# A change to a kernel

A Trainium2 kernel in raw Bass. Each change is traced through the code before it is run; then its result is given, and at the end why.

## The inputs

From the reference program:

~~~python
kernel_name = 'mk_decoder_postln_d2_seqx_r4_4818c7'
~~~

The reference program's inputs, by name, type and shape:

~~~text
x: float32 [32, 128, 256]
ctx_1024: float32 [32, 128, 256]
L0_attn_Wg: float32 [256, 256]
L0_attn_bg: float32 [256]
L0_attn_Wv: float32 [256, 256]
L0_attn_bv: float32 [256]
L0_attn_Wo: float32 [256, 256]
L0_attn_bo: float32 [256]
L0_xattn_Wq: float32 [256, 256]
L0_xattn_bq: float32 [256]
L0_xattn_Wk: float32 [256, 256]
L0_xattn_bk: float32 [256]
L0_xattn_Wv: float32 [256, 256]
L0_xattn_bv: float32 [256]
L0_xattn_Wo: float32 [256, 256]
L0_xattn_bo: float32 [256]
L0_ffn_w_int8: int32 [256, 256]
L0_ffn_weight_scale: float32 []
L0_ffn_bias: float32 [256]
L1_attn_ln_w: float32 [256]
L1_attn_ln_b: float32 [256]
L1_attn_v_w: float32 [512, 256]
L1_attn_v_b: float32 [512]
L1_attn_mx_w: float32 [1152, 256]
L1_attn_mx_b: float32 [1152]
L1_attn_h_w: float32 [256, 512]
L1_attn_h_b: float32 [256]
L1_attn_qk_gamma: float32 [2, 128]
L1_attn_qk_beta: float32 [2, 128]
L1_attn_ema_delta: float32 [256, 16, 1]
L1_attn_ema_alpha: float32 [256, 16, 1]
L1_attn_ema_beta: float32 [256, 16, 1]
L1_attn_ema_gamma: float32 [256, 16]
L1_attn_ema_omega: float32 [256]
L1_attn_rb_alpha: float32 [1, 128]
L1_attn_rb_beta: float32 [1, 128]
L1_xattn_Wq: float32 [1024, 256]
L1_xattn_bq: float32 [1024]
L1_xattn_Wk: float32 [1024, 256]
L1_xattn_bk: float32 [1024]
L1_xattn_Wv: float32 [1024, 256]
L1_xattn_bv: float32 [1024]
L1_xattn_Wo: float32 [256, 1024]
L1_xattn_bo: float32 [256]
L1_ffn_router_w: float32 [8, 256]
L1_ffn_w1: float32 [8, 256, 1024]
L1_ffn_w2: float32 [8, 1024, 256]
~~~

## The kernel

This version passes the check below. Parts that the changes do not touch are left out, as marked.

~~~python
import math
from contextlib import ExitStack
import numpy as np
import concourse.bass as bass
from concourse import mybir
F32 = mybir.dt.float32
BF16 = mybir.dt.bfloat16
I32 = mybir.dt.int32
U32 = mybir.dt.uint32
ALU = mybir.AluOpType
ACT = mybir.ActivationFunctionType
AX = mybir.AxisListType
P = 128
B, S, D = 32, 128, 256
TILES = B * S // P
H = 16
HALF = H // 2
HD = D // H
LN_EPS = 1e-5
def pipeline(eng, rounds, unroll, steps, depth=2):
# ... lines 21 to 35 left out
def item_done(eng, sem, n, inc=1):
    eng.wait_ge(sem, (n + 1) * inc)
def slot_free(eng, sem, n, depth, inc=1):
    if type(n) is int and n < depth:
        return
    eng.wait_ge(sem, (n + (1 - depth)) * inc)
class Kit:
    def __init__(self, nc, stack, name):
        self.nc, self.stack, self.name, self.sems = nc, stack, name, []
    def sb(self, name, shape, dt=F32):
        return self.stack.enter_context(self.nc.sbuf_tensor(f"{self.name}_{name}", shape, dt))
    def ps(self, name, shape, dt=F32):
        return self.stack.enter_context(self.nc.psum_tensor(f"{self.name}_{name}", shape, dt))
    def sem(self, name):
        handle = self.stack.enter_context(self.nc.semaphore(f"{self.name}_{name}"))
        self.sems.append(handle.num)
        return handle
# ... lines 53 to 58 left out
            def _(sp):
                for first, last in zip(firsts, lasts):
                    sp.sem_clear(range(first, last + 1))
def bcast(row, n=P):
    return row.partition_broadcast(n)
# ... lines 64 to 76 left out
        kit = Kit(nc, stack, "l0a")
# ... lines 78 to 81 left out
        ln = kit.sb("ln", [P, TILES, H])
# ... lines 83 to 87 left out
        kit = Kit(nc, stack, "l0ap")
        w = kit.sb("w", [P, 2, 2 * D])
        bias = kit.sb("bias", [P, 2 * D])
        x = kit.sb("x", [P, 2, D])
        xt = kit.sb("xt", [P, 2, D])
        sq = kit.sb("sq", [P, 2, D])
        inv = kit.sb("inv", [P, TILES, H])
        lo = kit.sb("lo", [P, TILES, H])
        ps_t = [kit.ps(f"ps_t{u}", [P, D]) for u in range(2)]
        ps_gv = [kit.ps(f"ps_gv{u}", [P, 2 * D]) for u in range(2)]
        w_loaded, b_loaded, made = kit.sem("w_loaded"), kit.sem("b_loaded"), kit.sem("ident_made")
        x_loaded = [kit.sem(f"x_loaded{u}") for u in range(2)]
# ... lines 100 to 105 left out
            def _(sp):
                sp.dma_start(w[:, :, :], wgv.rearrange("(k p) n -> p k n", p=P)).then_inc(w_loaded, 16)
                sp.dma_start(bias[:, :], bcast(bgv)).then_inc(b_loaded, 16)
                def load(k, u):
                    slot_free(sp, xt_ready, 2 * k + u, 2)
                    sp.dma_start(x[:, u, :], x_in[2 * k + u, :, :]).then_inc(x_loaded[u], 16)
                pipeline(sp, TILES // 2, 2, [(0, load)])
# ... lines 113 to 157 left out
                def sum_squares(k, u):
                    n = 2 * k + u
                    item_done(dve, squared, n)
                    dve.tensor_reduce(n2[:, n, :], sq[:, u, :].rearrange("p (h d) -> p h d", h=H),
                                      AX.X, ALU.add).then_inc(summed, 1)
# ... lines 163 to 180 left out
        kit = Kit(nc, stack, "l0ah")
# ... lines 182 to 199 left out
        st = kit.sb("st", [P, 2, 6, HALF])
# ... lines 201 to 364 left out
                def store(k, u):
                    item_done(sp, normalised, 2 * k + u)
                    sp.dma_start(att_out[k, :, u * P:(u + 1) * P], o[:, u, :, :].rearrange("p h d -> p (h d)")).then_inc(o_stored[u], 16)
# ... lines 368 to 373 left out
        self.stats = kit.sb("ln_stats", [P, 2, 6])
        self.mv = kit.sb("ln_mv", [P, 2, 2])
        self.ve = kit.sb("ln_ve", [P, 2, 1])
        self.rstd = kit.sb("ln_rstd", [P, 2, 1])
        self.half = kit.sb("ln_half", [P, 1])
        self.spare = kit.sb("ln_spare", [P, 1])
        self.eps = kit.sb("ln_eps", [P, 1])
        self.half_set = kit.sem("ln_half_set")
        self.stats_done, self.mv_done = kit.sem("ln_stats_done"), kit.sem("ln_mv_done")
        self.ve_done, self.rstd_done = kit.sem("ln_ve_done"), kit.sem("ln_rstd_done")
    def preset(self, pool):
        pool.memset(self.half[:, :], -0.5).then_inc(self.half_set, 1)
        pool.memset(self.eps[:, :], LN_EPS).then_inc(self.half_set, 1)
        pool.wait_ge(self.half_set, 2)
# ... lines 388 to 394 left out
    def root(self, pool, n, u, normed):
        item_done(pool, self.mv_done, n)
        pool.tensor_tensor(self.ve[:, u, :], self.mv[:, u, 1:2], self.eps[:, :], ALU.add).then_inc(self.ve_done, 1)
        item_done(pool, self.ve_done, n)
        slot_free(pool, normed, n, 2)
        pool.tensor_tensor(self.rstd[:, u, :], self.ve[:, u, :], self.half[:, :], ALU.pow).then_inc(self.rstd_done, 1)
    def apply(self, dve, out, r, n, u, normed):
        item_done(dve, self.rstd_done, n)
        dve.tensor_scalar(out, r, self.mv[:, u, 0:1], self.rstd[:, u, :], ALU.subtract, ALU.mult).then_inc(normed, 1)
def attention_output(nc, name, att, w, bo, x_in, x_out):
    feats = att.shape[2]
    chunks = feats // P
    with ExitStack() as stack:
        kit = Kit(nc, stack, name)
        ident = kit.sb("ident", [P, P])
        wo = kit.sb("wo", [P, chunks, D])
        bias = kit.sb("bias", [P, D])
        a = kit.sb("a", [P, 2, feats])
        at = kit.sb("at", [P, 2, feats])
        x = kit.sb("x", [P, 2, D])
        xb = kit.sb("xb", [P, 2, D])
        r = kit.sb("r", [P, 2, D])
        y = kit.sb("y", [P, 2, D])
        ps_t = [kit.ps(f"ps_t{u}", [P, feats]) for u in range(2)]
        ps_y = [kit.ps(f"ps_y{u}", [P, D]) for u in range(2)]
        w_loaded, b_loaded, made = kit.sem("w_loaded"), kit.sem("b_loaded"), kit.sem("ident_made")
        a_loaded = [kit.sem(f"a_loaded{u}") for u in range(2)]
        x_loaded = [kit.sem(f"x_loaded{u}") for u in range(2)]
        stored = [kit.sem(f"stored{u}") for u in range(2)]
        transposed, at_copied, projected = kit.sem("transposed"), kit.sem("at_copied"), kit.sem("projected")
        x_biased, residual_done, normed = kit.sem("x_biased"), kit.sem("residual_done"), kit.sem("normed")
        norm = NormSteps(kit)
        with nc.Block() as block:
# ... lines 428 to 431 left out
                def load(k, u):
                    n = 2 * k + u
                    slot_free(sp, transposed, n, 2)
                    sp.dma_start(a[:, u, :], att[n, :, :]).then_inc(a_loaded[u], 16)
                    slot_free(sp, x_biased, n, 2)
                    sp.dma_start(x[:, u, :], x_in[n, :, :]).then_inc(x_loaded[u], 16)
# ... lines 438 to 466 left out
                def store(k, u):
                    n = 2 * k + u
                    item_done(act, normed, n)
                    act.dma_start(x_out[n, :, :], y[:, u, :]).then_inc(stored[u], 16)
# ... lines 471 to 478 left out
                def bias_x(k, u):
                    n = 2 * k + u
                    item_done(pool, x_loaded[u], k, 16)
                    slot_free(pool, residual_done, n, 2)
                    pool.tensor_tensor(xb[:, u, :], x[:, u, :], bias[:, :], ALU.add).then_inc(x_biased, 1)
                def root(k, u):
                    norm.root(pool, 2 * k + u, u, normed)
                pipeline(pool, TILES // 2, 2, [(1, root), (0, bias_x)])
            @block.vector
            def _(dve):
# ... lines 489 to 496 left out
                def apply(k, u):
                    n = 2 * k + u
                    slot_free(dve, stored[u], k, 1, 16)
                    norm.apply(dve, y[:, u, :], r[:, u, :], n, u, normed)
                pipeline(dve, TILES // 2, 2, [(0, residual), (1, apply)])
        kit.clear_semaphores()
def l0_xattn(nc, x_in, ctx, wq, wk, wv, bq, bk, bv, att_out):
    with ExitStack() as stack:
        kit = Kit(nc, stack, "l0x")
        ident = kit.sb("ident", [P, P])
        identb = kit.sb("identb", [P, P], BF16)
# ... lines 508 to 520 left out
        st = kit.sb("st", [P, 2, 2, HALF])
        o = kit.sb("o", [P, 2, HALF, HD])
        ps_t = kit.ps("ps_t", [P, 4, P])
# ... lines 524 to 535 left out
        with nc.Block() as block:
# ... lines 537 to 547 left out
            def _(sp):
# ... lines 549 to 556 left out
                def load(k, b):
                    for c, src in enumerate((x_in, ctx)):
                        slot_free(sp, xct_ready, k, 2)
                        sp.dma_start(xc[:, b, c, :], src[k, :, :]).then_inc(xc_loaded[c][b], 16)
                def store(n, k, b, u):
                    item_done(sp, normalised, n)
                    sp.dma_start(att_out[k, :, u * P:(u + 1) * P],
                                 o[:, u, :, :].rearrange("p h d -> p (h d)")).then_inc(o_stored[u], 16)
# ... lines 565 to 568 left out
            def _(pe):
# ... lines 570 to 618 left out
                def apply(n, k, b, u):
# ... lines 620 to 632 left out
            def _(act):
# ... lines 634 to 637 left out
                def copy_xct(k, b):
                    item_done(act, xct_ready, k)
                    slot_free(act, v_projected, k, 2)
                    act.activation(xct[:, b, :, :].rearrange("p a n -> p (a n)"),
                                   ps_t[:, :, :].rearrange("p a n -> p (a n)"), ACT.Copy).then_inc(xct_copied, 1)
                def exponentials(n, k, b, u):
                    item_done(act, shifted, n)
                    slot_free(act, high_transposed, n, 2)
                    act.activation(e[:, u, :, :], sx[:, u, :, :], ACT.Exp, scale=HD ** -0.5).then_inc(exped, 1)
                def copy_et(n, k, b, u):
                    item_done(act, low_transposed, n)
                    slot_free(act, applied, n, 2)
                    act.activation(et[:, u, 0:4, :], ps_e[:, :, :], ACT.Copy).then_inc(et_low_copied, 1)
                pipeline(act, TILES // 2, 4, [(2, per_unit(copy_et)), (0, per_tile(copy_xct)), (1, per_unit(exponentials))])
            @block.vector
            def _(dve):
# ... lines 654 to 662 left out
                def add_kv(k, b):
# ... lines 664 to 666 left out
                    dve.tensor_tensor(va[:, b, :, 0:HD], ps_t[:, 0:2, :].rearrange("p a (h d) -> p (a h) d", d=HD),
                                      b_v[:, :].rearrange("p (h d) -> p h d", d=HD), ALU.add).then_inc(v_biased, 1)
                def shift(n, k, b, u):
                    item_done(dve, scored, n)
                    dve.tensor_reduce(st[:, u, 0, :], ps_s[:, :, 0:2, :], AX.X, ALU.max).then_inc(maxed, 1)
                    item_done(dve, maxed, n)
                    slot_free(dve, exped, n, 2)
                    dve.tensor_tensor(sx[:, u, :, :].rearrange("p (r g) j -> p r g j", g=2), ps_s[:, :, 0:2, :],
                                      st[:, u, 0, :].rearrange("p (r g) -> p r g", g=2).unsqueeze(3).to_broadcast([P, 4, 2, P]),
                                      ALU.subtract).then_inc(shifted, 1)
# ... lines 677 to 680 left out
                def normalise(n, k, b, u):
                    item_done(dve, applied, n)
                    po = ps_o[:, 0:HALF * (HD + 1)].rearrange("p (h d) -> p h d", d=HD + 1)
                    dve.reciprocal(st[:, u, 1, :], po[:, :, HD]).then_inc(rowsum_inv, 1)
                    item_done(dve, rowsum_inv, n)
                    slot_free(dve, o_stored[u], k, 1, 16)
                    dve.tensor_tensor(o[:, u, :, :], po[:, :, 0:HD], spread(st[:, u, 1, :], HD), ALU.mult).then_inc(normalised, 1)
# ... lines 688 to 695 stand in the diff
        identb = kit.sb("identb", [P, P], BF16)
# ... lines 697 to 905 stand in the diff
        kit = Kit(nc, stack, "mc")
        prm = kit.sb("prm", [P, 3, 2, NE])
        gm = kit.sb("gm", [P, 2, NE])
        om = kit.sb("om", [P, 2])
        pa = kit.sb("pa", [P, 2, 2, NE])
        q = kit.sb("q", [P, 3, 2, NE])
        cf = kit.sb("cf", [P, 2, 2, NE])
# ... lines 913 to 921 left out
        ps = [kit.ps(f"ps{i}", [P, 4, BM]) for i in range(2)]
        names = ("loaded", "x_loaded", "sig_done", "pa_done", "q_done", "log_done", "coef_done", "lag_set", "arg_done",
                 "exp_done", "prod_done", "k_done", "pad_zeroed", "pad_done", "pad_stored", "t_zeroed", "t_loaded",
                 "convolved", "activated", "stored")
        (loaded, x_loaded, sig_done, pa_done, q_done, log_done, coef_done, lag_set, arg_done,
         exp_done, prod_done, k_done, pad_zeroed, pad_done, pad_stored, t_zeroed, t_loaded,
         convolved, activated, stored) = (kit.sem(n) for n in names)
        with nc.Block() as block:
            @block.sync
            def _(sp):
# ... lines 932 to 935 left out
                for g in range(G):
                    sp.dma_start(xg[L * g:L * g + L, :, :], xn[:, :, CH * g:CH * g + CH]).then_inc(x_loaded, 16)
# ... lines 938 to 947 left out
                for g in range(G):
                    sp.dma_start(mx_out[:, :, CH * g:CH * g + CH], o[L * g:L * g + L, :, :]).then_inc(stored, 16)
                sp.wait_ge(stored, 16 * G)
            @block.gpsimd
            def _(pool):
                pool.iota(lag[:, :], pattern=[[1, L]], base=0, channel_multiplier=0,
                          allow_small_or_imprecise_dtypes=True).then_inc(lag_set, 1)
                pool.memset(kp[:, :, 0:L - 1], 0.0).then_inc(pad_zeroed, 1)
                pool.memset(t[:, :, :], 0.0).then_inc(t_zeroed, 1)
# ... lines 957 to 969 left out
            def _(dve):
# ... lines 971 to 980 left out
                for h in range(2):
                    ins = dve.tensor_tensor(arg[:, h, :, :], q[:, 2, h, :].unsqueeze(2).to_broadcast([P, NE, L]),
# ... lines 983 to 986 left out
                for h in range(2):
                    ins = dve.tensor_tensor(kr[:, h, :, :], ex[:, h, :, :],
# ... lines 989 to 1007 left out
def mega_attn(nc, x_in, xn_in, mx_in, m, x_out):
    G = 4
    NG, GP = TILES // G, G * P
    XT = 3
    with ExitStack() as stack:
        kit = Kit(nc, stack, "ma")
# ... lines 1014 to 1034 left out
        x2 = kit.sb("x2", [P, 2, G, D])
# ... lines 1036 to 1043 left out
        st = kit.sb("st", [P, 3, G])
# ... lines 1045 to 1047 left out
        stats = kit.sb("stats", [P, G, 6])
        mv = kit.sb("mv", [P, 2, G, 2])
        ve, rstd = kit.sb("ve", [P, G]), kit.sb("rstd", [P, 2, G])
        half, eps = kit.sb("half", [P, G]), kit.sb("eps", [P, G])
        ps_t = [kit.ps(f"ps_t{i}", [P, 4, P]) for i in range(2)]
# ... lines 1053 to 1068 left out
        xin_loaded = [[kit.sem(f"{c}_loaded{u}") for u in range(2)] for c in ("xn", "mx")]
        x_loaded = [kit.sem(f"x_loaded{u}") for u in range(3)]
        stored = [kit.sem(f"stored{u}") for u in range(2)]
# ... lines 1072 to 1074 left out
        rows = [(b_v, m["bv"]), (b_uh, m["buh"]), (b_h, m["bh"])]
        W_LOADS = 16 * (len(loads) + len(rows) + 5)
        with nc.Block() as block:
            @block.sync
            def _(sp):
                def load(g):
                    slot_free(sp, xt_ready, g, 2, 4)
                    for c, src in ((1, mx_in), (0, xn_in)):
                        for t in range(G):
                            sp.dma_start(xin[:, g % 2, c, t, :], tiles(src)[G * g + t, :, :, :]).then_inc(xin_loaded[c][g % 2], 16)
# ... lines 1085 to 1089 left out
                def store(g):
                    for t in range(G):
                        item_done(sp, normed, G * g + t)
                        sp.dma_start(tiles(x_out)[G * g + t, :, :, :], y[:, g % 2, t, :]).then_inc(stored[g % 2], 16)
# ... lines 1094 to 1122 left out
                def root(g):
                    item_done(pool, mv_done, g, G)
                    pool.tensor_tensor(ve[:, :], mv[:, g % 2, :, 1], eps[:, :], ALU.add).then_inc(ve_done, 1)
                    item_done(pool, ve_done, g)
                    slot_free(pool, normed, g, 2, G)
                    pool.tensor_tensor(rstd[:, g % 2, :], ve[:, :], half[:, :], ALU.pow).then_inc(rstd_done, 1)
# ... lines 1129 to 1409 left out
def l1_xattn(nc, x_in, ctx, w, att_out):
    W, QH = 64, 4
# ... lines 1412 to 1418 left out
        kit = Kit(nc, stack, "l1x")
# ... lines 1420 to 1431 left out
        st = kit.sb("st", [P, 2, 2, QH])
        o = kit.sb("o", [P, 2, QH, W])
        ps_t = kit.ps("ps_t", [P, 4, P])
# ... lines 1435 to 1450 left out
            def _(pool):
                identity_f32(nc, pool, ident, made)
# ... lines 1453 to 1459 left out
                def load(t, b):
                    for c, src in enumerate((x_in, ctx)):
                        slot_free(sp, xct_ready, t, 2)
                        sp.dma_start(xc[:, b, c, :], src[t, :, :]).then_inc(xc_loaded[c][b], 16)
                def store(n, t, b, j, s):
                    item_done(sp, normalised, n)
                    sp.dma_start(att_out[t, :, QF * j:QF * j + QF],
                                 o[:, s, :, :].rearrange("p h d -> p (h d)")).then_inc(o_stored[s], 16)
# ... lines 1468 to 1567 left out
EXPERTS, FFN, TOPK = 8, 1024, 2
# ... lines 1569 to 1572 left out
        kit = Kit(nc, stack, "moe")
# ... lines 1574 to 1579 left out
def moe_route(nc, x_in, router, acc, gate, slot, expert):
    N = TILES * EXPERTS
    with ExitStack() as stack:
        kit = Kit(nc, stack, "mr")
# ... lines 1584 to 1590 left out
        before = kit.sb("before", [P, EXPERTS, EXPERTS])
# ... lines 1592 to 1595 left out
        at = kit.sb("at", [P, GROUPS])
        cnt = kit.sb("cnt", [P, EXPERTS])
        grp = kit.sb("grp", [P, EXPERTS])
        sums = kit.sb("sums", [P, EXPERTS, EXPERTS])
# ... lines 1600 to 1613 left out
        ps_t = [kit.ps(f"ps_t{u}", [P, 2, P]) for u in range(2)]
# ... lines 1615 to 1621 left out
        LOAD = 4
        x_loaded = [kit.sem(f"x_loaded{i}") for i in range(TILES // LOAD)]
# ... lines 1624 to 1642 left out
            def _(sp):
                sp.dma_start(rw[:, :, :], router.rearrange("(k p) n -> p k n", p=P)).then_inc(w_loaded, 16)
                for i in range(TILES // LOAD):
                    sp.dma_start(acc[:, LOAD * i:LOAD * i + LOAD, :],
                                 x_in[LOAD * i:LOAD * i + LOAD, :, :].rearrange("t p d -> p t d")).then_inc(x_loaded[i], 16)
# ... lines 1648 to 1689 left out
                def then(ins):
                    ins.then_inc(step, 1)
                    count[0] += 1
                    dve.wait_ge(step, count[0])
# ... lines 1694 to 1749 left out
def moe_experts(nc, w12, acc, gate, slot, expert, xs, xs_zeroed, ys, x_out):
    FC, Q, WB, XB, HB, YB = FFN // P, GROUP // P, 6, 4, 4, 4
    W2 = 2 * FFN
    with ExitStack() as stack:
        kit = Kit(nc, stack, "me")
# ... lines 1755 to 1762 left out
        stats = kit.sb("stats", [P, TILES, 6])
        mv = kit.sb("mv", [P, TILES, 2])
        std = kit.sb("std", [P, TILES])
        rstd = kit.sb("rstd", [P, TILES])
        eps = kit.sb("eps", [P, 1])
        out = kit.sb("out", [P, YB, D])
        ps_t = [kit.ps(f"ps_t{i}", [P, 2, GROUP]) for i in range(2)]
        ps_h = [kit.ps(f"ps_h{i}", [P, 2, GROUP]) for i in range(HB)]
        ps_y = [kit.ps(f"ps_y{i}", [P, 2 * D]) for i in range(Q)]
# ... lines 1772 to 1775 left out
        w_loaded = [kit.sem(f"w_loaded{i}") for i in range(WB)]
# ... lines 1777 to 1779 left out
        stored = [kit.sem(f"stored{i}") for i in range(YB)]
        with nc.Block() as block:
# ... lines 1782 to 1800 left out
            def _(sp):
# ... lines 1802 to 1812 left out
                def store(t):
                    item_done(sp, normed, t)
                    sp.dma_start(x_out[t, :, :], out[:, t % YB, :]).then_inc(stored[t % YB], 16)
# ... lines 1816 to 1848 left out
            def _(act):
# ... lines 1850 to 1854 left out
                def store_y(j):
                    item_done(act, y_copied, j, Q)
                    act.dma_start(ys[GROUP * j:GROUP * j + GROUP, :].rearrange("(q p) d -> p q d", p=P),
                                  yo[:, j % 2, :, :]).then_inc(yo_stored[j % 2], 16)
                unrolled(GROUPS, [(0, gelu), (2, store_y)])
                act.wait_ge(eps_set, 1)
                def root(b):
                    at = slice(YB * b, YB * b + YB)
                    act.wait_ge(mv_done, YB * (b + 1))
                    act.activation(std[:, at], mv[:, at, 1], ACT.Sqrt, bias=eps[:, :]).then_inc(std_done, 1)
                unrolled(TILES // YB, [(0, root)])
            @block.vector
            def _(dve):
# ... lines 1868 to 1889 left out
                def invert(b):
                    at = slice(YB * b, YB * b + YB)
                    item_done(dve, std_done, b)
                    dve.reciprocal(rstd[:, at], std[:, at]).then_inc(rstd_done, 1)
                def apply(t):
# ... lines 1895 to 1898 left out
                    dve.tensor_scalar(out[:, t % YB, :], acc[:, t, :], mv[:, t, 0:1], rstd[:, t:t + 1],
                                      ALU.subtract, ALU.mult).then_inc(normed, 1)
                unrolled(TILES, [(0, combine), (YB + 2, apply)])
        kit.clear_semaphores()
def unrolled(count, steps):
    for s in range(count + max(lag for lag, _ in steps)):
        for lag, f in steps:
            if 0 <= s - lag < count:
                f(s - lag)
GROUP = 256
GROUPS = (TOPK * B * S - EXPERTS) // GROUP + EXPERTS
MAX_GROUPS = B * S // GROUP
SLOTS = GROUPS * GROUP
def zero_rows(nc, kit, xs):
    zero = kit.sb("zero", [P, D])
    zero_set, zeroed = kit.sem("zero_set"), kit.sem("zeroed")
    with nc.Block() as block:
        @block.vector
        def _(dve):
            dve.memset(zero[:, :], 0.0).then_inc(zero_set, 1)
        @block.sync
        def _(sp):
            sp.wait_ge(zero_set, 1)
            sp.dma_start(xs.rearrange("(p n) d -> p n d", p=P),
                         zero[:, :].unsqueeze(1).to_broadcast([P, SLOTS // P, D])).then_inc(zeroed, 16)
    return zeroed
def decoder(nc, t, out):
    with ExitStack() as stack:
        decoder_stages(nc, t, out, Kit(nc, stack, "dec"))
def decoder_stages(nc, t, out, kit):
    xs = nc.dram_tensor("xs", (SLOTS, D), F32, kind="Internal").ap()
    xs_zeroed = zero_rows(nc, kit, xs)
    x1, x2, x3, x4, x5 = (nc.dram_tensor(f"x{n}", (TILES, P, D), F32, kind="Internal").ap() for n in range(1, 6))
    att0 = nc.dram_tensor("att0", (TILES, P, D), F32, kind="Internal").ap()
    l0_attn(nc, t["x"], t["wgv"], t["bgv"], att0)
    attention_output(nc, "l0ao", att0, t["wo0"], t["bo0"], t["x"], x1)
# ... lines 1935 to 1944 stand in the diff
    l1_xattn(nc, x4, t["ctx"], {k[1:]: v for k, v in t.items() if k[0] == "y"}, att2)
    attention_output(nc, "l1xo", att2, t["ywo"], t["ybo"], x4, x5)
    l1_moe(nc, x5, t["router"], t["w12"], xs, xs_zeroed, out)
def kernel(**inputs):
    import concourse.bacc as bacc
    from concourse.bass_utils import run_bass_kernel_spmd
    def a(name):
# ... lines 1952 to 1956 left out
    arrays = {
# ... lines 1958 to 1964 left out
        "fw": a("L0_ffn_w_int8").T, "fs": a("L0_ffn_weight_scale").reshape(1), "fb": a("L0_ffn_bias"),
# ... lines 1966 to 1968 left out
    half = Z // 2
    angle = np.exp(np.arange(half) * (-math.log(10000.0) / half))[:, None] * np.arange(L)[None, :]
    rot = np.stack([np.concatenate([np.cos(angle)] * 2), np.concatenate([-np.sin(angle), np.sin(angle)])], axis=1)
    same = np.where(np.arange(P)[:, None] % BQ == np.arange(P)[None, :] % BQ, 0.0, -1e30)
    ab = np.stack([a("L1_attn_rb_alpha")[0], a("L1_attn_rb_beta")[0]])
    arrays |= {
        "mlnw": a("L1_attn_ln_w"), "mlnb": a("L1_attn_ln_b"),
# ... lines 1976 to 2001 left out
~~~

## The check

Each version is built for the chip and then run in the instruction-level simulator with its race detector on. The run must end, and the outputs must be finite and agree with the reference within bounds. A version can fail by a data race, a semaphore race, a deadlock, NaN or inf, wrong values, a read of memory that it has not written, or a refusal by the build. The simulator fills memory that was never written with NaN and refuses most reads of bytes that still belong to an earlier tile.

## Change 1, to the kernel above

~~~diff
--- before.py
+++ after.py
@@ -688,8 +688,10 @@
                 pipeline(dve, TILES // 2, 4, [(1, per_unit(shift)), (0, per_tile(add_q)), (2, per_unit(copy_et)), (0, per_tile(add_kv)),
                                               (3, per_unit(normalise))])
         kit.clear_semaphores()
-def l0_ffn(nc, x_in, w_int, w_scale, bias_row, x_out):
+def l0_ffn(nc, x_in, w_int, w_scale, bias_row, ln_w, ln_b, x_out, xn_out):
     magic = 1.5 * 2.0 ** 23
+    G = 4
+    NG = TILES // G
     with ExitStack() as stack:
         kit = Kit(nc, stack, "ffn")
         ident = kit.sb("ident", [P, P])
@@ -697,209 +699,242 @@
         w_i = kit.sb("w_i", [P, 2, D], I32)
         w = kit.sb("w", [P, 2, D], BF16)
         ws = kit.sb("ws", [P, 1])
-        wsd = kit.sb("wsd", [P, 1])
+        wsd = kit.sb("wsd", [P, G])
         bias = kit.sb("bias", [P, D])
-        x = kit.sb("x", [P, 2, D])
-        xb = kit.sb("xb", [P, 2, D])
+        lnw, lnb = kit.sb("lnw", [P, D]), kit.sb("lnb", [P, D])
+        x = kit.sb("x", [P, 3, G, D])
+        xb = kit.sb("xb", [P, 2, G, D])
         sq = kit.sb("sq", [P, D])
-        st = kit.sb("st", [P, 2, 8])
-        half = kit.sb("half", [P, 1])
-        xs = kit.sb("xs", [P, 2, D])
-        xq = kit.sb("xq", [P, 2, D], BF16)
-        xqt = kit.sb("xqt", [P, 2, D], BF16)
-        r = kit.sb("r", [P, 2, D])
-        y = kit.sb("y", [P, 2, D])
-        ps_t = [kit.ps(f"ps_t{u}", [P, D], BF16) for u in range(2)]
-        ps_y = [kit.ps(f"ps_y{u}", [P, D]) for u in range(2)]
-        names = ("made", "made_b", "w_loaded", "w_ready", "wsd_ready", "half_set", "x_biased", "squares_summed", "maxed",
-                 "ms_done", "rms_done", "top_done", "top_inv", "scale_done", "yscale_done", "scaled", "quantised",
-                 "transposed", "xqt_copied", "multiplied", "residual_done", "normed")
-        (made, made_b, w_loaded, w_ready, wsd_ready, half_set, x_biased, squares_summed, maxed,
-         ms_done, rms_done, top_done, top_inv, scale_done, yscale_done, scaled, quantised,
-         transposed, xqt_copied, multiplied, residual_done, normed) = (kit.sem(n) for n in names)
-        x_loaded = [kit.sem(f"x_loaded{u}") for u in range(2)]
-        stored = [kit.sem(f"stored{u}") for u in range(2)]
-        norm = NormSteps(kit)
+        sums = kit.sb("sums", [P, 2, G])
+        st = kit.sb("st", [P, 2, 7, G])
+        neg, half = kit.sb("neg", [P, G]), kit.sb("half", [P, G])
+        eps = kit.sb("eps", [P, G])
+        xs = kit.sb("xs", [P, G, D])
+        xq = kit.sb("xq", [P, G, D], BF16)
+        xqt = kit.sb("xqt", [P, 2, G, P], BF16)
+        r = kit.sb("r", [P, 2, G, D])
+        stats = kit.sb("stats", [P, G, 6])
+        mv = kit.sb("mv", [P, 2, G, 2])
+        ln = kit.sb("ln", [P, 2, 8, G])
+        y, xh, xw, xn = (kit.sb(n, [P, 2, G, D]) for n in ("y", "xh", "xw", "xn"))
+        ps_t = [kit.ps(f"ps_t{u}", [P, 2, G, P], BF16) for u in range(2)]
+        ps_y = [[kit.ps(f"ps_y{u}{j}", [P, 2, D]) for j in range(2)] for u in range(2)]
+        names = ("made", "made_b", "w_loaded", "w_ready", "wsd_ready", "set", "x_biased", "squares_summed", "maxed",
+                 "ms_done", "rms_done", "top_done", "top_inv", "rate_done", "scale_done", "yscale_done", "scaled", "quantised",
+                 "transposed", "xqt_copied", "multiplied", "residual_done", "stats_done", "mv_done", "ln_step", "ln_done",
+                 "normed", "renormed", "weighted", "shifted")
+        (made, made_b, w_loaded, w_ready, wsd_ready, set_, x_biased, squares_summed, maxed,
+         ms_done, rms_done, top_done, top_inv, rate_done, scale_done, yscale_done, scaled, quantised,
+         transposed, xqt_copied, multiplied, residual_done, stats_done, mv_done, ln_step, ln_done,
+         normed, renormed, weighted, shifted) = (kit.sem(n) for n in names)
+        x_loaded = [kit.sem(f"x_loaded{u}") for u in range(3)]
+        y_stored = [kit.sem(f"y_stored{u}") for u in range(2)]
+        xn_stored = [kit.sem(f"xn_stored{u}") for u in range(2)]
+        def rows(a, g):
+            return a[G * g:G * g + G, :, :].rearrange("t p d -> p t d")
+        def over_group(row):
+            return row.unsqueeze(1).to_broadcast([P, G, D])
         with nc.Block() as block:
             @block.sync
             def _(sp):
+                def load(g):
+                    slot_free(sp, x_biased, g, 3)
+                    slot_free(sp, maxed, g, 3)
+                    slot_free(sp, scaled, g, 3, G)
+                    slot_free(sp, squares_summed, g, 3, G)
+                    sp.dma_start(x[:, g % 3, :, :], rows(x_in, g)).then_inc(x_loaded[g % 3], 16)
+                def store_y(g):
+                    item_done(sp, normed, g, G)
+                    sp.dma_start(rows(x_out, g), y[:, g % 2, :, :]).then_inc(y_stored[g % 2], 16)
+                def store_xn(g):
+                    item_done(sp, shifted, g)
+                    sp.dma_start(rows(xn_out, g), xn[:, g % 2, :, :]).then_inc(xn_stored[g % 2], 16)
+                load(0)
                 sp.dma_start(w_i[:, :, :], w_int.rearrange("(k p) n -> p k n", p=P)).then_inc(w_loaded, 16)
                 sp.dma_start(ws[:, :], bcast(w_scale)).then_inc(w_loaded, 16)
                 sp.dma_start(bias[:, :], bcast(bias_row)).then_inc(w_loaded, 16)
-                def load(k, u):
-                    n = 2 * k + u
-                    slot_free(sp, x_biased, n, 2)
-                    slot_free(sp, squares_summed, n, 2)
-                    slot_free(sp, scaled, n, 2)
-                    sp.dma_start(x[:, u, :], x_in[n, :, :]).then_inc(x_loaded[u], 16)
-                pipeline(sp, TILES // 2, 2, [(0, load)])
+                sp.dma_start(lnw[:, :], bcast(ln_w)).then_inc(w_loaded, 16)
+                sp.dma_start(lnb[:, :], bcast(ln_b)).then_inc(w_loaded, 16)
+                for s in range(1, NG + 3):
+                    if s < NG:
+                        load(s)
+                    if 0 <= s - 2 < NG:
+                        store_y(s - 2)
+                    if 0 <= s - 3 < NG:
+                        store_xn(s - 3)
+                for u in range(2):
+                    sp.wait_ge(y_stored[u], 16 * NG // 2)
+                    sp.wait_ge(xn_stored[u], 16 * NG // 2)
             @block.gpsimd
             def _(pool):
                 identity_f32(nc, pool, ident, made)
-                norm.preset(pool)
-                pool.memset(half[:, :], -0.5).then_inc(half_set, 1)
-                pool.wait_ge(half_set, 1)
-                pool.wait_ge(w_loaded, 3 * 16)
-                def rms(k, u):
-                    n = 2 * k + u
-                    item_done(pool, ms_done, n)
-                    slot_free(pool, scale_done, n, 2)
-                    pool.tensor_tensor(st[:, u, 3:4], st[:, u, 2:3], half[:, :], ALU.pow).then_inc(rms_done, 1)
-                def bias_x(k, u):
-                    n = 2 * k + u
-                    item_done(pool, x_loaded[u], k, 16)
-                    slot_free(pool, residual_done, n, 2)
-                    pool.tensor_tensor(xb[:, u, :], x[:, u, :], bias[:, :], ALU.add).then_inc(x_biased, 1)
-                def root(k, u):
-                    norm.root(pool, 2 * k + u, u, normed)
-                pipeline(pool, TILES // 2, 2, [(0, rms), (0, bias_x), (1, root)])
+                pool.memset(half[:, :], -0.5).then_inc(set_, 1)
+                pool.memset(neg[:, :], -1.0).then_inc(set_, 1)
+                pool.memset(eps[:, :], LN_EPS).then_inc(set_, 1)
+                pool.wait_ge(set_, 3)
+                pool.wait_ge(w_loaded, 5 * 16)
+                def rms(g):
+                    item_done(pool, ms_done, g)
+                    pool.tensor_tensor(st[:, g % 2, 1, :], st[:, g % 2, 0, :], half[:, :], ALU.pow).then_inc(rms_done, 1)
+                def bias_x(g):
+                    item_done(pool, x_loaded[g % 3], g // 3, 16)
+                    slot_free(pool, residual_done, g, 2, G)
+                    pool.tensor_tensor(xb[:, g % 2, :, :], x[:, g % 3, :, :], over_group(bias[:, :]), ALU.add).then_inc(x_biased, 1)
+                count = [0]
+                def then(ins):
+                    ins.then_inc(ln_step, 1)
+                    count[0] += 1
+                    pool.wait_ge(ln_step, count[0])
+                def roots(g):
+                    item_done(pool, mv_done, g, G)
+                    slot_free(pool, normed, g, 2, G)
+                    slot_free(pool, renormed, g, 2, G)
+                    mean, var = mv[:, g % 2, :, 0], mv[:, g % 2, :, 1]
+                    at = [ln[:, g % 2, i, :] for i in range(8)]
+                    then(pool.tensor_tensor(at[2], var, eps[:, :], ALU.add))
+                    then(pool.tensor_tensor(at[0], at[2], half[:, :], ALU.pow))
+                    pool.tensor_tensor(at[3], mean, at[0], ALU.mult).then_inc(ln_step, 1)
+                    pool.tensor_tensor(at[4], var, at[0], ALU.mult).then_inc(ln_step, 1)
+                    count[0] += 2
+                    pool.wait_ge(ln_step, count[0])
+                    pool.tensor_tensor(at[1], at[3], neg[:, :], ALU.mult).then_inc(ln_done, 1)
+                    then(pool.tensor_tensor(at[5], at[4], at[0], ALU.mult))
+                    then(pool.tensor_tensor(at[6], at[5], eps[:, :], ALU.add))
+                    then(pool.tensor_tensor(at[2], at[6], half[:, :], ALU.pow))
+                    pool.tensor_tensor(at[7], at[2], at[0], ALU.mult).then_inc(ln_done, 1)
+                def affine(g):
+                    item_done(pool, renormed, g, G)
+                    slot_free(pool, shifted, g, 2)
+                    pool.tensor_tensor(xw[:, g % 2, :, :], xh[:, g % 2, :, :], over_group(lnw[:, :]), ALU.mult).then_inc(weighted, 1)
+                    item_done(pool, weighted, g)
+                    slot_free(pool, xn_stored[g % 2], g // 2, 1, 16)
+                    pool.tensor_tensor(xn[:, g % 2, :, :], xw[:, g % 2, :, :], over_group(lnb[:, :]), ALU.add).then_inc(shifted, 1)
+                for s in range(NG + 2):
+                    if s < NG:
+                        rms(s)
+                        bias_x(s)
+                    if 0 <= s - 1 < NG:
+                        roots(s - 1)
+                    if 0 <= s - 2 < NG:
+                        affine(s - 2)
             @block.scalar
             def _(act):
                 act.wait_ge(made, 2)
                 act.activation(identb[:, :], ident[:, :], ACT.Copy).then_inc(made_b, 1)
-                act.wait_ge(w_loaded, 3 * 16)
+                def sum_squares(g):
+                    item_done(act, x_loaded[g % 3], g // 3, 16)
+                    slot_free(act, ms_done, g, 2)
+                    for t in range(G):
+                        slot_free(act, squares_summed, G * g + t, 1)
+                        act.activation(sq[:, :], x[:, g % 3, t, :], ACT.Square, accum_out=sums[:, g % 2, t:t + 1]).then_inc(squares_summed, 1)
+                def copy_xqt(g):
+                    item_done(act, transposed, g)
+                    slot_free(act, multiplied, g, 1, G)
+                    act.activation(xqt[:, :, :, :], ps_t[g % 2][:, :, :, :], ACT.Copy).then_inc(xqt_copied, 1)
+                def apply(g):
+                    act.wait_ge(ln_done, 2 * g + 1)
+                    slot_free(act, y_stored[g % 2], g // 2, 1, 16)
+                    for t in range(G):
+                        act.activation(y[:, g % 2, t, :], r[:, g % 2, t, :], ACT.Identity, scale=ln[:, g % 2, 0, t:t + 1],
+                                       bias=ln[:, g % 2, 1, t:t + 1]).then_inc(normed, 1)
+                sum_squares(0)
+                act.wait_ge(w_loaded, 5 * 16)
                 act.activation(w[:, :, :], w_i[:, :, :], ACT.Copy).then_inc(w_ready, 1)
-                def sum_squares(k, u):
-                    n = 2 * k + u
-                    item_done(act, x_loaded[u], k, 16)
-                    slot_free(act, squares_summed, n, 1)
-                    slot_free(act, ms_done, n, 2)
-                    act.activation(sq[:, :], x[:, u, :], ACT.Square, accum_out=st[:, u, 0:1]).then_inc(squares_summed, 1)
-                def copy_xqt(k, u):
-                    n = 2 * k + u
-                    item_done(act, transposed, n)
-                    slot_free(act, multiplied, n, 2)
-                    act.activation(xqt[:, u, :], ps_t[u][:, :], ACT.Copy).then_inc(xqt_copied, 1)
-                def store(k, u):
-                    n = 2 * k + u
-                    item_done(act, normed, n)
-                    act.dma_start(x_out[n, :, :], y[:, u, :]).then_inc(stored[u], 16)
-                pipeline(act, TILES // 2, 2, [(0, sum_squares), (1, copy_xqt), (3, store)])
-                for u in range(2):
-                    act.wait_ge(stored[u], 16 * TILES // 2)
+                for s in range(1, NG + 2):
+                    if s < NG:
+                        sum_squares(s)
+                    if 0 <= s - 1 < NG:
+                        copy_xqt(s - 1)
+                    if 0 <= s - 2 < NG:
+                        apply(s - 2)
             @block.tensor
             def _(pe):
                 pe.wait_ge(made_b, 1)
                 pe.wait_ge(w_ready, 1)
-                def transposes(k, u):
-                    n = 2 * k + u
-                    item_done(pe, quantised, n)
-                    slot_free(pe, xqt_copied, n, 2)
-                    for c in range(2):
-                        last = pe.transpose(ps_t[u][:, c * P:(c + 1) * P], xq[:, u, c * P:(c + 1) * P], identb[:, :])
+                def transposes(g):
+                    item_done(pe, quantised, g)
+                    slot_free(pe, xqt_copied, g, 2)
+                    for t in range(G):
+                        for c in range(2):
+                            last = pe.transpose(ps_t[g % 2][:, c, t, :], xq[:, t, c * P:(c + 1) * P], identb[:, :])
                     last.then_inc(transposed, 1)
-                def multiply(k, u):
-                    n = 2 * k + u
-                    item_done(pe, xqt_copied, n)
-                    slot_free(pe, residual_done, n, 2)
-                    for c in range(2):
-                        last = pe.matmul(ps_y[u][:, :], xqt[:, u, c * P:(c + 1) * P], w[:, c, :], start=c == 0, stop=c == 1)
-                    last.then_inc(multiplied, 1)
-                pipeline(pe, TILES // 2, 2, [(0, transposes), (1, multiply)])
+                def multiply(g):
+                    item_done(pe, xqt_copied, g)
+                    slot_free(pe, residual_done, g, 2, G)
+                    for t in range(G):
+                        for c in range(2):
+                            last = pe.matmul(ps_y[g % 2][t // 2][:, t % 2, :], xqt[:, c, t, :], w[:, c, :], start=c == 0, stop=c == 1)
+                        last.then_inc(multiplied, 1)
+                for s in range(NG):
+                    transposes(s)
+                    multiply(s)
             @block.vector
             def _(dve):
-                dve.wait_ge(w_loaded, 3 * 16)
-                dve.tensor_scalar(wsd[:, :], ws[:, :], 1.0 / 127.0, None, ALU.mult).then_inc(wsd_ready, 1)
+                def statistics(g):
+                    item_done(dve, x_loaded[g % 3], g // 3, 16)
+                    dve.tensor_reduce(sums_max(g), x[:, g % 3, :, :], AX.X, ALU.max, apply_absolute_value=True).then_inc(maxed, 1)
+                    item_done(dve, squares_summed, g, G)
+                    dve.tensor_scalar(st[:, g % 2, 0, :], sums[:, g % 2, :], 1.0 / D, 1e-6, ALU.mult, ALU.add).then_inc(ms_done, 1)
+                def sums_max(g):
+                    return st[:, g % 2, 2, :]
+                def quantise(g):
+                    item_done(dve, rms_done, g)
+                    item_done(dve, maxed, g)
+                    dve.tensor_tensor(st[:, g % 2, 3, :], sums_max(g), st[:, g % 2, 1, :], ALU.mult).then_inc(rate_done, 1)
+                    dve.wait_ge(rate_done, 2 * g + 1)
+                    dve.tensor_scalar(st[:, g % 2, 3, :], st[:, g % 2, 3, :], 1e-5, None, ALU.max).then_inc(top_done, 1)
+                    item_done(dve, top_done, g)
+                    dve.reciprocal(st[:, g % 2, 4, :], st[:, g % 2, 3, :]).then_inc(top_inv, 1)
+                    dve.tensor_tensor(st[:, g % 2, 6, :], st[:, g % 2, 3, :], wsd[:, :], ALU.mult).then_inc(yscale_done, 1)
+                    item_done(dve, top_inv, g)
+                    dve.tensor_tensor(st[:, g % 2, 5, :], st[:, g % 2, 4, :], st[:, g % 2, 1, :], ALU.mult).then_inc(rate_done, 1)
+                    dve.wait_ge(rate_done, 2 * g + 2)
+                    dve.tensor_scalar(st[:, g % 2, 5, :], st[:, g % 2, 5, :], 127.0, None, ALU.mult).then_inc(scale_done, 1)
+                    item_done(dve, scale_done, g)
+                    slot_free(dve, quantised, g, 1)
+                    for t in range(G):
+                        dve.tensor_scalar(xs[:, t, :], x[:, g % 3, t, :], st[:, g % 2, 5, t:t + 1], magic, ALU.mult, ALU.add).then_inc(scaled, 1)
+                    item_done(dve, scaled, g, G)
+                    slot_free(dve, transposed, g, 1)
+                    dve.tensor_scalar(xq[:, :, :], xs[:, :, :], magic, 127.0, ALU.subtract, ALU.min).then_inc(quantised, 1)
+                def residual(g):
+                    item_done(dve, x_biased, g)
+                    slot_free(dve, normed, g, 2, G)
+                    item_done(dve, yscale_done, g)
+                    for t in range(G):
+                        item_done(dve, multiplied, G * g + t)
+                        dve.scalar_tensor_tensor(out=r[:, g % 2, t, :], in0=ps_y[g % 2][t // 2][:, t % 2, :],
+                                                 scalar=st[:, g % 2, 6, t:t + 1], in1=xb[:, g % 2, t, :],
+                                                 op0=ALU.mult, op1=ALU.add).then_inc(residual_done, 1)
+                    for t in range(G):
+                        item_done(dve, residual_done, G * g + t)
+                        slot_free(dve, mv_done, G * g + t, G)
+                        dve.bn_stats(stats[:, t, :], r[:, g % 2, t, :]).then_inc(stats_done, 1)
+                    for t in range(G):
+                        item_done(dve, stats_done, G * g + t)
+                        slot_free(dve, ln_done, g, 2, 2)
+                        dve.bn_aggr(mv[:, g % 2, t, :], stats[:, t, :]).then_inc(mv_done, 1)
+                def renorm(g):
+                    dve.wait_ge(ln_done, 2 * g + 2)
+                    slot_free(dve, weighted, g, 2)
+                    for t in range(G):
+                        dve.tensor_scalar(xh[:, g % 2, t, :], r[:, g % 2, t, :], mv[:, g % 2, t, 0:1], ln[:, g % 2, 7, t:t + 1],
+                                          ALU.subtract, ALU.mult).then_inc(renormed, 1)
+                dve.wait_ge(w_loaded, 5 * 16)
+                dve.tensor_scalar(wsd[:, :], ws[:, :].to_broadcast([P, G]), 1.0 / 127.0, None, ALU.mult).then_inc(wsd_ready, 1)
                 dve.wait_ge(wsd_ready, 1)
-                def statistics(k, u):
-                    n = 2 * k + u
-                    item_done(dve, squares_summed, n)
-                    dve.tensor_reduce(st[:, u, 1:2], x[:, u, :], AX.X, ALU.max, apply_absolute_value=True).then_inc(maxed, 1)
-                    slot_free(dve, rms_done, n, 2)
-                    dve.tensor_scalar(st[:, u, 2:3], st[:, u, 0:1], 1.0 / D, 1e-6, ALU.mult, ALU.add).then_inc(ms_done, 1)
-                def quantise(k, u):
-                    n = 2 * k + u
-                    item_done(dve, rms_done, n)
-                    item_done(dve, maxed, n)
-                    dve.tensor_scalar(st[:, u, 4:5], st[:, u, 1:2], st[:, u, 3:4], 1e-5, ALU.mult, ALU.max).then_inc(top_done, 1)
-                    item_done(dve, top_done, n)
-                    dve.reciprocal(st[:, u, 5:6], st[:, u, 4:5]).then_inc(top_inv, 1)
-                    item_done(dve, top_inv, n)
-                    dve.tensor_scalar(st[:, u, 6:7], st[:, u, 5:6], st[:, u, 3:4], 127.0, ALU.mult, ALU.mult).then_inc(scale_done, 1)
-                    slot_free(dve, residual_done, n, 2)
-                    dve.tensor_tensor(st[:, u, 7:8], st[:, u, 4:5], wsd[:, :], ALU.mult).then_inc(yscale_done, 1)
-                    item_done(dve, scale_done, n)
-                    slot_free(dve, quantised, n, 2)
-                    dve.tensor_scalar(xs[:, u, :], x[:, u, :], st[:, u, 6:7], magic, ALU.mult, ALU.add).then_inc(scaled, 1)
-                    item_done(dve, scaled, n)
-                    slot_free(dve, transposed, n, 2)
-                    dve.tensor_scalar(xq[:, u, :], xs[:, u, :], magic, 127.0, ALU.subtract, ALU.min).then_inc(quantised, 1)
-                def residual(k, u):
-                    n = 2 * k + u
-                    item_done(dve, multiplied, n)
-                    item_done(dve, x_biased, n)
-                    item_done(dve, yscale_done, n)
-                    slot_free(dve, normed, n, 2)
-                    dve.scalar_tensor_tensor(out=r[:, u, :], in0=ps_y[u][:, :], scalar=st[:, u, 7:8], in1=xb[:, u, :],
-                                             op0=ALU.mult, op1=ALU.add).then_inc(residual_done, 1)
-                    item_done(dve, residual_done, n)
-                    norm.statistics(dve, r[:, u, :], n, u, normed)
-                def apply(k, u):
-                    n = 2 * k + u
-                    slot_free(dve, stored[u], k, 1, 16)
-                    norm.apply(dve, y[:, u, :], r[:, u, :], n, u, normed)
-                pipeline(dve, TILES // 2, 2, [(0, statistics), (2, residual), (0, quantise), (3, apply)])
+                for s in range(NG + 2):
+                    if s < NG:
+                        statistics(s)
+                    if 0 <= s - 1 < NG:
+                        residual(s - 1)
+                    if s < NG:
+                        quantise(s)
+                    if 0 <= s - 2 < NG:
+                        renorm(s - 2)
         kit.clear_semaphores()
 L, BM, Z, HV, NE = B, S, 128, 512, 16
 BQ = P // L
-def mega_norm(nc, x_in, ln_w, ln_b, xn_out):
-    with ExitStack() as stack:
-        kit = Kit(nc, stack, "mn")
-        wb = kit.sb("wb", [P, 2, D])
-        x = kit.sb("x", [P, 2, D])
-        xh = kit.sb("xh", [P, 2, D])
-        xw = kit.sb("xw", [P, 2, D])
-        y = kit.sb("y", [P, 2, D])
-        wb_loaded, normed, scaled, shifted = (kit.sem(n) for n in ("wb_loaded", "normed", "scaled", "shifted"))
-        x_loaded = [kit.sem(f"x_loaded{u}") for u in range(2)]
-        stored = [kit.sem(f"stored{u}") for u in range(2)]
-        norm = NormSteps(kit)
-        with nc.Block() as block:
-            @block.sync
-            def _(sp):
-                sp.dma_start(wb[:, 0, :], bcast(ln_w)).then_inc(wb_loaded, 16)
-                sp.dma_start(wb[:, 1, :], bcast(ln_b)).then_inc(wb_loaded, 16)
-                def load(k, u):
-                    n = 2 * k + u
-                    slot_free(sp, normed, n, 2)
-                    sp.dma_start(x[:, u, :], x_in[n, :, :]).then_inc(x_loaded[u], 16)
-                pipeline(sp, TILES // 2, 2, [(0, load)])
-            @block.vector
-            def _(dve):
-                def statistics(k, u):
-                    n = 2 * k + u
-                    item_done(dve, x_loaded[u], k, 16)
-                    norm.statistics(dve, x[:, u, :], n, u, normed)
-                def apply(k, u):
-                    n = 2 * k + u
-                    slot_free(dve, scaled, n, 2)
-                    norm.apply(dve, xh[:, u, :], x[:, u, :], n, u, normed)
-                pipeline(dve, TILES // 2, 2, [(0, statistics), (1, apply)])
-            @block.gpsimd
-            def _(pool):
-                norm.preset(pool)
-                pool.wait_ge(wb_loaded, 32)
-                def root(k, u):
-                    norm.root(pool, 2 * k + u, u, normed)
-                def affine(k, u):
-                    n = 2 * k + u
-                    item_done(pool, normed, n)
-                    slot_free(pool, shifted, n, 2)
-                    pool.tensor_tensor(xw[:, u, :], xh[:, u, :], wb[:, 0, :], ALU.mult).then_inc(scaled, 1)
-                    item_done(pool, scaled, n)
-                    slot_free(pool, stored[u], k, 1, 16)
-                    pool.tensor_tensor(y[:, u, :], xw[:, u, :], wb[:, 1, :], ALU.add).then_inc(shifted, 1)
-                pipeline(pool, TILES // 2, 2, [(0, root), (1, affine)])
-            @block.scalar
-            def _(act):
-                def store(k, u):
-                    n = 2 * k + u
-                    item_done(act, shifted, n)
-                    act.dma_start(xn_out[n, :, :], y[:, u, :]).then_inc(stored[u], 16)
-                pipeline(act, TILES // 2, 2, [(1, store)])
-                for u in range(2):
-                    act.wait_ge(stored[u], 16 * TILES // 2)
-        kit.clear_semaphores()
 def mega_conv(nc, xn, ema, gamma, omega, toep, mx_out):
     G, CH = 4, D // 4
     with ExitStack() as stack:
@@ -1935,10 +1970,9 @@
     att1 = nc.dram_tensor("att1", (TILES, P, D), F32, kind="Internal").ap()
     l0_xattn(nc, x1, t["ctx"], t["xwq"], t["xwk"], t["xwv"], t["xbq"], t["xbk"], t["xbv"], att1)
     attention_output(nc, "l0xo", att1, t["xwo"], t["xbo"], x1, x2)
-    l0_ffn(nc, x2, t["fw"], t["fs"], t["fb"], x3)
     xn, mx = (nc.dram_tensor(n, (L, BM, D), F32, kind="Internal").ap() for n in ("xn", "mx"))
     toep = nc.dram_tensor("toep", (L, D, L), F32, kind="Internal").ap()
-    mega_norm(nc, x3, t["mlnw"], t["mlnb"], xn)
+    l0_ffn(nc, x2, t["fw"], t["fs"], t["fb"], t["mlnw"], t["mlnb"], x3, xn)
     mega_conv(nc, xn, t["ema"], t["emag"], t["emao"], toep, mx)
     mega_attn(nc, x3, xn, mx, {k[1:]: v for k, v in t.items() if k[0] == "m"}, x4)
     att2 = nc.dram_tensor("att2", (TILES, P, 4 * D), F32, kind="Internal").ap()
~~~

### Trace

1. The diff, hunk by hunk.
- `l0_ffn` gains `ln_w, ln_b, xn_out`, with `G = 4` and `NG = 8`.
- Buffers become group-wide: `x` has 3 slots, `xb`, `r`, `y`, `xh`, `xw`, `xn` have 2, and `xs`, `xq`, `xqt` have one. `sums`, `st`, `mv` and `ln` are banks of small columns.
- PSUM: `ps_t[u]` is [P,2,G,P] BF16 and `ps_y[u][j]` is [P,2,D] F32.
- Semaphores: `rate_done`, `ln_step`, `ln_done`, `renormed`, `weighted`, `shifted`, `y_stored` and `xn_stored` are new, and `x_loaded` has three.
- All five engine bodies are rewritten as unrolled loops.
- `mega_norm` and its call are removed; `l0_ffn` now fills `xn`.

2. Space. `ps_t[u]` takes 2·4·128·2 = 2048 bytes, one bank. `ps_y[u][j]` takes 2·256·4 = 2048 bytes, one bank. Two plus four gives six banks of eight. In SBUF, `x` is 12 KiB, `xb` and `r` are 8 KiB each, the four output buffers total 32 KiB, and the rest is small. All of it is far below the limit.

3. Loads of `x`. `load(3)` waits for `x_biased` 1, `maxed` 1, `scaled` 4 and `squares_summed` 4. These are the four readers of slot 0. `load(7)` asks for 5, 5, 20 and 20. Each reader waits for `x_loaded[g % 3]` at `(g//3+1)*16`, and those waits pass before another load can be issued on that semaphore. `w_loaded` is awaited only at its full 80. Both close.

4. ScalarE. `sq` is guarded by `slot_free(act, squares_summed, G * g + t, 1)`. `sums` is guarded by `ms_done` for g-2. `copy_xqt(g)` waits for `multiplied` 4g, so the single `xqt` is free, and for `transposed` g+1. The scale and bias of `apply` are [P,1] pointer operands, which the Trainium skill's ScalarE page allows.

5. Small columns on VectorE. For g=0, `rate_done` reaches 1 before the in-place max, and `top_done` 1 precedes the reciprocal. `rate_done` 2 precedes the multiply by 127, and `scale_done` 1 precedes the reads of column 5. For g=2, column 3 was last read by the reciprocal and the yscale product of g=0. Those were awaited through `top_inv` and, in `residual(0)`, `yscale_done`. Column 1 is rewritten by `rms(2)` only after `ms_done` 3, and VectorE awaited `scale_done` 1 earlier. No stale value appears.

6. `ln` on Pool. `roots(0)` awaits each step through `ln_step`. Column 2 is reused only after `at[0]` is complete. `ln_done` rises for `at[1]`, then for `at[7]`, with three awaited steps between them. `apply` waits for 2g+1 and `renorm` for 2g+2. `roots(2)` waits for `normed` 4 and `renormed` 4, both readers of the slot.

7. Can the loops block each other? First trips: VectorE `statistics(0)`, `quantise(0)`, `statistics(1)`, `residual(0)`. The last needs `multiplied`, hence `copy_xqt(0)`, which ScalarE issues after `sum_squares(1)`; that needs only `load(1)`. SP at s=3 issues `load(3)` before `store_y(1)`, and that store needs `apply(1)`, which follows `sum_squares(3)`. At s=3 `load(3)` is already issued, so it is met. In the middle, `residual(4)` needs `normed` 12 from `apply(2)`, at ScalarE s=4. Last: `apply(7)` at s=9, `affine(7)` at s=9 and `store_xn(7)` at s=10. The final waits are 16·4 per slot, matching four stores each. No cycle is found.

8. PSUM output of the product. PE runs `pe.matmul(ps_y[g % 2][t // 2][:, t % 2, :], ...)` and then `last.then_inc(multiplied, 1)` per t. VectorE runs `item_done(dve, multiplied, G * g + t)` and reads `ps_y[g % 2][t // 2][:, t % 2, :]`. Does that wait cover the whole bank? For g=0, t=0 VectorE proceeds at `multiplied` 1 and reads bytes 0 to 1023 of `ps_y[0][0]`. PE's next two matmuls, for t=1, write bytes 1024 to 2047 of that same tensor, all 128 partitions. No wait stands on PE between t=0 and t=1; its only one is `slot_free(pe, residual_done, g, 2, G)` before the loop. The same pair occurs at t=2 against t=3, and for every g. The Trainium skill's PSUM page says a TensorE write and a VectorE read in one bank and quadrant collide even at disjoint columns, and must be guarded by bank. This pair has no order.

9. Could another wait hide it? `residual(0)` also waits for `x_biased` 1 and `yscale_done` 1, both of which precede or ignore the products. `transposed` is not awaited there for this purpose either. The access remains open. The accumulation itself is sound: group t=0 is finished before the `start` of t=1 clears the bank's bits, and data stays. So values would agree.

10. `r` and `mv` reuse on VectorE. `residual(2)` waits for `normed` 4, now ScalarE's reads. VectorE's own `renorm(0)` also reads `r[:, 0]` and `mv[:, 0]`, and no wait for `renormed` stands before `residual(2)`. The reads come a whole `statistics(3)` earlier on VectorE's queue. The Trainium skill does not say that a same-engine write after read needs a semaphore. This is a second doubt.

11. Outputs. `xh`, `xw` and `xn` reuse are guarded by `weighted`, `shifted` and `xn_stored`. `xn_out` is (32,128,256), which equals the tile shape, so `rows` gives the same layout as the removed stage. The final store waits also finish `x3` and `xn` before `mega_conv`. The second root computes rstd of y's variance, var·rstd², plus eps, times rstd, which is the norm of a normed row without its mean. It agrees with the removed stage up to rounding.

12. Weighing. Synchronisation counts, space, layout and arithmetic hold. The open item is step 8: VectorE reads half a PSUM bank while PE, unordered, may write the other half, at every group. The forecast is a data race by bank conflict. The remaining doubt is whether actual timing or the detector's granularity lets disjoint halves through.

Verdict before the run: it fails with a data race (chance of passing: 36 in 100).

### Result

The version failed with a data race.

~~~text
PsumBankConflict: PSUM bank conflict (core 0): DVE READ(ffn_ps_y00) and the earlier PE WRITE(ffn_ps_y00) both use PSUM bank 2, partitions 0-31, and nothing orders them: the earlier instruction is PE instruction #4748 and engine DVE is only synchronized with PE instructions through #4746.
Prior Instruction I-3899 :  PE Matmult out=[dt.float32@ffn_ps_y00_set+256:[[512, 128], [1, 256]]] in=[dt.bfloat16@ffn_w_set+256:[[512, 128], [1, 256]], dt.bfloat16@ffn_xqt_set+640:[[1024, 128], [1, 128]]] start_tensor_calc=False stop_tensor_calc=True tile_size=(128, 128) tile_position=(0, 0)  update:S[ffn_multiplied]++1
Current Instruction I-4077 : DVE TensorScalarPtr wait:S[ffn_multiplied]>=1 out=[dt.float32@ffn_r_set:[[2048, 128], [1, 256]]] in=[dt.float32@ffn_ps_y00_set:[[512, 128], [1, 256]], dt.float32@ffn_st_set+24:[[56, 128], [1, 1]], dt.float32@ffn_xb_set:[[2048, 128], [1, 256]]] op0=AluOpType.mult reverse0=False op1=AluOpType.add reverse1=False apply_transpose=False is_tensor_scalar_addr=False is_scalar_tensor_tensor=True is_tensor_tensor_scan=False negate_second_output=False  update:S[ffn_residual_done]++1
~~~

## Trying a fix

Step 8 found it: PE #4748 is the t=1 product into `ps_y[0][0]` at +256, while the DVE read waits for `multiplied` 1. Each read must await both products of its bank. The `renormed` wait closes step 10's doubt over `r` and `mv`.

~~~diff
--- before.py
+++ after.py
@@ -902,6 +902,7 @@
                     slot_free(dve, normed, g, 2, G)
                     item_done(dve, yscale_done, g)
-                    for t in range(G):
-                        item_done(dve, multiplied, G * g + t)
+                    slot_free(dve, renormed, g, 2, G)
+                    for t in range(G):
+                        item_done(dve, multiplied, G * g + t // 2 * 2 + 1)
                         dve.scalar_tensor_tensor(out=r[:, g % 2, t, :], in0=ps_y[g % 2][t // 2][:, t % 2, :],
                                                  scalar=st[:, g % 2, 6, t:t + 1], in1=xb[:, g % 2, t, :],
~~~

Reads t=0 and 1 now wait for `multiplied` 4g+2, and t=2 and 3 for 4g+4, so no product enters a bank being read. PE needs only residuals of g-2 for these counts, and `renorm(g-2)` is issued before `residual(g)`, so neither wait can deadlock. No space or increment changes. The remaining risk is a fault elsewhere in the rewritten stage that the stop at g=0 hid. Chance of passing: 85 in 100.

The patched version passed the check.

The run confirms that the two added orderings together pass; the patched version was not run on a chip. The bank wait cures the fault and gives up only the overlap of an even tile's read with the odd tile's product. The `renormed` wait, untested alone, is not proven necessary. The forecast's "PE needs only residuals of g-2" omits `item_done(pe, xqt_copied, g)`, which is met because `quantise(g)` precedes `residual(g)`.

## Why change 1 failed

The rule is on the Trainium skill's PSUM page: order two engines by bank and quadrant, not by address. The old kernel gave each tile its own `ps_y[u]`, written again only after `residual_done`.

On a chip the page reports a PSUM_COLLISION error and mostly wrong data for colliding reads even at disjoint columns, whenever the accesses overlap in time.

The trace in hindsight. The trace's verdict was right, and step 8 decided it. Its remark that the only wait on PE is the `slot_free` is inexact: `item_done(pe, xqt_copied, g)` also stands before the loop, and for g=0 the `slot_free` emits no wait. Neither stands between t=0 and t=1, so the conclusion holds. Step 9's "So values would agree" holds only for the accumulation bits, since a colliding read can return wrong data.

Step 12's doubt, whether disjoint halves pass the detector, is settled: they do not. Step 10's doubt, `residual(2)` rewriting `r` after `renorm(0)` without a `renormed` wait, is not settled. The patched version adds `slot_free(dve, renormed, g, 2, G)`, and no run shows the version without that wait but with the bank fault cured.

To carry over. When a change packs several matmul outputs into one PSUM bank, check that every TensorE write to that bank and quadrant is ordered either before or after each read of it by another engine. A count reached after the write to the reader's own columns does not order a later write to other columns of the bank.
